# A change to a kernel

A Trainium2 kernel in raw Bass for eight cores. Each change is traced through the code before it is run; then its result is given, and at the end why.

## The inputs

From the reference program:

~~~python
kernel_name = 'mk_seq_preln_d1_jaxref_4096_ecf172'
def setup_inputs(seed: int = 0):
    np.random.seed(seed)
    _w = jnp.asarray
    def _L0_attn_setup():
        import jax, jax.numpy as jnp
        import numpy as np
        B, S, D_IN = (2, 2048, 4096)
        D_OUT, N_HEADS, N_KV = (4096, 32, 8)
        HEAD_DIM = D_OUT // N_HEADS
        GROUP = N_HEADS // N_KV
        CTX = 4096
        ROPE_BASE = 10000.0
        def precompute_rope(head_dim, theta_base, context_length):
            inv_freq = 1.0 / theta_base ** (jnp.arange(0, head_dim, 2, dtype=jnp.float32) / head_dim)
            pos = jnp.arange(context_length, dtype=jnp.float32)
            angles = pos[:, None] * inv_freq[None, :]
            angles = jnp.concatenate([angles, angles], axis=1)
            return (jnp.cos(angles), jnp.sin(angles))
        def compute_rope(x, cos, sin):
            s, hd = (x.shape[2], x.shape[3])
            x1, x2 = (x[..., :hd // 2], x[..., hd // 2:])
            rotated = jnp.concatenate([-x2, x1], axis=-1)
            c = cos[:s][None, None]
            si = sin[:s][None, None]
            return x * c + rotated * si
        key = jax.random.key(seed)
        kx, kq, kk, kv, ko = jax.random.split(key, 5)
        scale = 0.02
        x = jax.random.normal(kx, (B, S, D_IN), dtype=jnp.float32)
        Wq = jax.random.normal(kq, (D_IN, D_OUT), dtype=jnp.float32) * scale
        Wk = jax.random.normal(kk, (D_IN, N_KV * HEAD_DIM), dtype=jnp.float32) * scale
        Wv = jax.random.normal(kv, (D_IN, N_KV * HEAD_DIM), dtype=jnp.float32) * scale
        Wo = jax.random.normal(ko, (D_OUT, D_OUT), dtype=jnp.float32) * scale
        cos, sin = precompute_rope(HEAD_DIM, ROPE_BASE, CTX)
        return {'x': x, 'Wq': Wq, 'Wk': Wk, 'Wv': Wv, 'Wo': Wo, 'cos': cos, 'sin': sin}
    _L0_attn_in = _L0_attn_setup()
    def _L0_ffn_setup():
        import jax, jax.numpy as jnp
        import numpy as np
        key = jax.random.key(seed)
        k = jax.random.split(key, 6)
        x = jax.random.normal(k[0], (4, 2048, 4096), jnp.float32)
        W = jax.random.normal(k[1], (4096, 4096), jnp.float32) * 0.02
        bias = jax.random.normal(k[2], (4096,), jnp.float32) * 0.02
        A = jax.random.normal(k[3], (16, 16, 4096), jnp.float32) * 0.02
        Bf = jax.random.normal(k[4], (16, 4096, 16), jnp.float32) * 0.02
        coeffs = jax.random.uniform(k[5], (16,), jnp.float32)
        scales = jnp.full((16,), 0.5, jnp.float32)
        return {'x': x, 'W': W, 'bias': bias, 'A': A, 'Bf': Bf, 'coeffs': coeffs, 'scales': scales}
    _L0_ffn_in = _L0_ffn_setup()
    _d = {
        "L0_attn_x": _L0_attn_in["x"],
        "L0_attn_Wq": _L0_attn_in["Wq"],
        "L0_attn_Wk": _L0_attn_in["Wk"],
        "L0_attn_Wv": _L0_attn_in["Wv"],
        "L0_attn_Wo": _L0_attn_in["Wo"],
        "L0_attn_cos": _L0_attn_in["cos"],
        "L0_attn_sin": _L0_attn_in["sin"],
        "L0_ffn_W": _L0_ffn_in["W"],
        "L0_ffn_bias": _L0_ffn_in["bias"],
        "L0_ffn_A": _L0_ffn_in["A"],
        "L0_ffn_Bf": _L0_ffn_in["Bf"],
        "L0_ffn_coeffs": _L0_ffn_in["coeffs"],
        "L0_ffn_scales": _L0_ffn_in["scales"],
    }
    _x0 = _d["L0_attn_x"]
    _d["L0_attn_x"] = jax.random.normal(jax.random.fold_in(jax.random.key(seed), 1), (8, 2048, 4096), dtype=_x0.dtype)
    del _x0
    return _d
~~~

## The kernel

This version passes the check below. Parts that the changes do not touch are left out, as marked.

~~~python
import math
from contextlib import ExitStack
import numpy as np
import ml_dtypes
import concourse.bass as bass
import concourse.mybir as mybir
from concourse.bass_utils import run_bass_kernel_spmd
F32 = mybir.dt.float32
BF16 = mybir.dt.bfloat16
AF = mybir.ActivationFunctionType
ALU = mybir.AluOpType
AX = mybir.AxisListType
S = 2048
D = 4096
HALF = 1024
NH = 32
NKV = 8
HD = 128
NKC = 32
RSQ = 1.0 / math.sqrt(HD)
EPS = 1e-5
LIFT = 35.0
TINY = 1.0e-18
WO, LORA, FFN, NT = 48, 80, 82, 114
NU = 2 * NT
SEM_NAMES = (
    "cid", "ctri", "csm", "cm", "wrow", "wx", "wxe",
    "w0", "w1", "w2", "xt0", "xt1", "xt2", "xt3", "xtb", "nr", "bs", "la", "lb", "lr", "rs", "xn", "lt", "lc",
    "cs", "sn", "ud", "pf", "t2", "qk", "sqd", "nm", "mx", "mq", "mkx", "mkr", "lk", "hk", "eb", "nb",
    "vt", "vc", "ks0", "ks1", "kl0", "kl1", "sc", "ex", "mk", "av", "da", "dn", "oc", "ln", "rb", "cx",
    "xl0", "xl1", "xl2", "xl3", "xs0", "xs1", "xb", "sw", "ax", "aq",
    "st", "smn", "sm2", "sv", "rr", "fold", "ss", "sb", "xa", "bf0", "bf1", "xf0", "xf1",
    "f2", "ot", "out0", "out1",
)
def unit_order(H):
    if H == 0:
        head = [(0, 0), (1, 0), (2, 0), (0, 1), (1, 1), (2, 1)]
    else:
        head = [(t, b) for t in range(3) for b in (0, 1)]
    return head + [(t, b) for t in range(3, NT) for b in (0, 1)]
USEQ = {(H, t, b): NU * H + i for H in (0, 1) for i, (t, b) in enumerate(unit_order(H))}
ROPE = {u: i for i, u in enumerate(u for u in USEQ if u[1] < WO and u[1] % 6 != 1)}
ROPE_UNITS = list(ROPE)
VNUM = {u: i for i, u in enumerate(u for u in USEQ if u[1] < WO and u[1] % 6 == 1)}
V_UNITS = list(VNUM)
def q_tile(h):
    return 6 * (h // 4) + 2 + h % 4
class Step:
    def __init__(self, H, h, j, pieces, diag, first, final):
        self.H, self.h, self.j = H, h, j
        self.pieces, self.diag, self.first, self.final = pieces, diag, first, final
        self.unit = 64 * H + 2 * h + j
        self.cols = max(c + 512 - q for _, c, q in pieces)
def steps_of(H, h, j):
    n = 4 * (2 * H + j)
    out = [Step(H, h, j, [(n, 0, 0), (n + 1, 512, 128)], 512, True, False),
           Step(H, h, j, [(n + 2, 0, 256), (n + 3, 256, 384)], 256, False, n == 0)]
    return out + [Step(H, h, j, [(k, 0, 0), (k + 1, 512, 0)], None, False, k == n - 2) for k in range(0, n, 2)]
STEPS = [st for H in (0, 1) for h in range(NH) for j in (0, 1) for st in steps_of(H, h, j)]
STEP_END = {}
DIAG = {}
SUMS = [0]
for _n, _st in enumerate(STEPS):
    STEP_END[_st.unit] = _n + 1
    if _st.diag:
        DIAG[_n] = len(DIAG)
    SUMS.append(SUMS[-1] + (3 if _st.diag and _st.final else 2))
def dense_order(H):
    out = []
    for t, b in unit_order(H):
        if t != WO:
            out += [(t, b, kc) for kc in range(NKC)]
        elif b == 0:
            out += [(t, 0, kc) for kc in range(28)] + [(t, 1, kc) for kc in range(28)]
            out += [(t, 0, kc) for kc in range(28, 32)] + [(t, 1, kc) for kc in range(28, 32)]
    return out
def score_places(H):
    base = 0 if H == 0 else STEP_END[63]
    at = {}
    for h in range(NH):
        g, i = divmod(h, 4)
        if g < 6:
# ... lines 83 to 94 left out
class Plan:
    def __init__(self):
        self.after = ({}, {})
        self.vec, self.act, self.pool, self.sync = [], [], [], []
        self.slots = []
        self.dbank = []
        self.pend = []
        self.n = 0
        self.t = 0.0
        self.hk_at = {}
        self.half_ctx = {}
        self.av_at = 0.0
        self.wait_hk = {}
        self.ln_first()
        for H in (0, 1):
            self.half(H)
        for lst in (self.vec, self.act, self.pool, self.sync):
            lst.sort(key=lambda e: e[:2])
    def put(self, lst, t, *what):
        self.n += 1
        lst.append((t, self.n, what))
    def later(self, t, *what):
        self.n += 1
        self.pend.append((t, self.n, what))
        self.pend.sort()
    def ln_tile(self, i, t0):
        for p in range(4):
            self.put(self.vec, t0 + 1.3 * p, "lnst", i, p)
        self.put(self.act, t0 + 5.3, "lnr", i)
        if i >= 8:
            self.put(self.vec, t0 + 6.6, "lnm", i)
        for p in range(4):
            if i < 8:
                self.put(self.vec, t0 + 5.9 + 0.1 * p, "lnx", i, p)
            else:
                self.put(self.act, t0 + 7.0 + 1.2 * p, "lnx", i, p)
        self.later(t0 + 8.5 if i < 8 else t0 + 14.0, "lntr", i, 0)
        self.later(t0 + 10.2 if i < 8 else t0 + 15.2, "lntr", i, 1)
    def ln_first(self):
        for i in range(8):
            if i >= 4:
                self.put(self.sync, 9.0 * (i - 3) + 9.0, "xld", i)
            self.ln_tile(i, 9.0 * (i + 1))
        self.put(self.vec, 50.0, "sneg", 0)
        self.later(100.0, "wexp")
    def emit(self, H, pos, what):
        kind = what[0]
        self.after[H].setdefault(pos, []).append(what)
        t = self.t
        if kind == "score":
            n = what[1]
            st = STEPS[n]
            self.slots.append(what)
            self.t = t = t + 0.216 * sum(512 - q for _, _, q in st.pieces) / 512
            self.put(self.act, t + 0.3, "exp", n)
            if st.diag:
                self.put(self.pool, t + 1.6, "mask", n)
            self.put(self.vec, t + (2.6 if st.diag else 1.7), "dsum", n)
            if st.final:
                self.later(t + (5.6 if st.diag else 4.4), "den", st.unit)
            self.av_at = max(self.av_at + 0.01, t + (3.8 if st.diag else 3.0))
            self.later(self.av_at, "av", n)
        elif kind == "av":
            n = what[1]
            st = STEPS[n]
            self.t = t = t + 0.216 * sum(512 - q for _, _, q in st.pieces) / 512
            if st.final:
                self.put(self.act, t + 0.2, "ocopy", st.unit)
                self.ctx_when_both(st.unit, t + 1.0)
                h = st.h
                if h == 27 and st.j == 1:
                    for i in range(4):
                        self.put(self.sync, t + 1.0, "xl", 64 * H + i)
                if H == 1 and h % 4 == 3 and h < 24 and st.j == 1:
                    self.put(self.sync, t + 1.0, "kl", h // 4 + 2)
        elif kind == "den":
            unit = what[1]
            self.dbank.append(what)
            self.t = t = t + 0.216
            self.put(self.act, t + 0.3, "rb", unit)
            self.ctx_when_both(unit, t + 2.0)
        elif kind == "norm":
            k = what[1]
            H, tile, b = ROPE_UNITS[k]
            g, m = divmod(tile, 6)
            self.dbank.append(what)
            self.t = t = t + 0.216
            self.put(self.vec, t + 0.3, "nmax", k)
            if m == 0 and b == 1:
                self.put(self.vec, t + 0.35, "mkr", H, g)
                self.put(self.act, t + 1.5, "hk", H, g)
                self.hk_at[H, g] = t + 1.5
                for unit, g2 in self.wait_hk.pop((H, g), []):
                    self.put(self.act, t + 1.6, "eb", unit, g2)
                    self.put(self.vec, t + 2.5, "nb", unit)
            elif m >= 2:
                unit = 64 * H + 2 * (4 * g + m - 2) + b
                if (H, g) in self.hk_at:
                    t = max(t, self.hk_at[H, g])
                    self.put(self.act, t + 1.6, "eb", unit, g)
                    self.put(self.vec, t + 2.5, "nb", unit)
                else:
                    self.wait_hk.setdefault((H, g), []).append((unit, g))
        elif kind == "vtr":
            self.dbank.append(what)
            self.t = t = t + 0.4
            self.put(self.act, t + 0.3, "vcopy", what[1])
        elif kind == "lntr":
            self.slots.append(what)
            self.t = t = t + 1.2
            self.put(self.act, t + 0.2, "lcopy", what[1], what[2])
            if what[1:] == (15, 1):
                self.put(self.sync, t + 1.0, "cs", 1)
                self.put(self.vec, t + 9.0, "sneg", 1)
        elif kind == "stat":
            self.slots.append(what)
            self.t = t = t + 1.8
            self.put(self.act, t + 0.2, "smn", what[1])
            self.put(self.vec, t + 1.1, "sv", what[1])
            self.put(self.act, t + 2.6, "srr", what[1])
        elif kind == "ssum":
            self.slots.append(what)
            self.t = t = t + 0.2
            self.put(self.act, t + 0.3, "scopy", what[1])
        elif kind == "wexp":
            self.dbank.append(what)
            self.t = t = t + 0.2
            self.put(self.act, t + 0.3, "wexpc")
    def ctx_when_both(self, unit, t):
        if unit in self.half_ctx:
            self.ctx_t = max(t, self.half_ctx.pop(unit))
            self.put(self.vec, self.ctx_t, "ctx", unit)
        else:
            self.half_ctx[unit] = t
    def unit_begin(self, H, tile, b):
        t = self.t
        if H == 0 and LORA <= tile + 1 < NT:
            self.put(self.vec, t + 2.6, "fold", tile + 1, b)
            if b == 1:
                self.later(t + 8.0, "ssum", tile + 1)
    def unit_end(self, H, tile, b):
        t, pl = self.t, self.put
        u = (H, tile, b)
        if u in ROPE:
            k = ROPE[u]
            pl(self.vec, t + 0.1, "rope1", k)
            pl(self.vec, t + 2.2, "rope2", k)
            pl(self.act, t + 3.2, "sq", k)
            self.later(t + 5.0, "norm", k)
            if H == 0 and tile % 6 == 0 and b == 1:
                pl(self.sync, t + 4.0, "kspill", tile // 6)
        elif u in VNUM:
            pl(self.vec, t + 0.1, "vev", VNUM[u])
            self.later(t + 1.6, "vtr", VNUM[u])
            if H == 0 and b == 1:
                pl(self.sync, t + 4.0, "vspill", tile // 6)
        elif tile < LORA:
            i = 64 * H + 2 * (tile - WO) + b
            pl(self.vec, t + 0.1, "xp", i)
            pl(self.vec, t + 0.9, "ax", i)
            pl(self.act, t + 0.9, "xb", i)
            pl(self.act, t + 1.5, "wsq", i)
            pl(self.vec, t + 2.3, "aq", i)
            pl(self.sync, t + 0.9, "xst", i)
            if 2 * (tile - WO) + b < 60:
                pl(self.sync, t + 1.0, "xl", i + 4)
            if tile == LORA - 1:
                self.later(t + 3.6, "stat", 2 * H + b)
                if b == 1:
                    pl(self.sync, t + 3.0, "xf", 64 * H)
                    pl(self.sync, t + 3.1, "xf", 64 * H + 1)
                    pl(self.pool, t + 0.3, "bload", 32 * H)
                    pl(self.pool, t + 0.3, "bload", 32 * H + 1)
                    if H == 0:
                        self.ln_second(t)
        elif tile < FFN:
            pl(self.vec, t + 0.1, "xa", H, tile - LORA, b)
        else:
            i = 64 * H + 2 * (tile - FFN) + b
            pl(self.vec, t + 0.1, "ffn", i)
            pl(self.sync, t + 2.5, "ost", i)
            if i % 64 < 62:
                pl(self.sync, t + 2.6, "xf", i + 2)
        if b == 1:
            w = NT * H + tile + 3
            if w < 2 * NT:
                pl(self.pool, t + 0.05, "wload", w)
            if FFN <= tile < NT - 2:
                pl(self.pool, t + 0.06, "bload", 32 * H + tile - FFN + 2)
    def ln_second(self, t):
        self.put(self.sync, t + 2.5, "xld", 8)
        for i in range(8, 16):
            t0 = t + 24.0 + 56.0 * (i - 8)
            self.ln_tile(i, t0)
            if i < 15:
                self.put(self.sync, t0 + 12.5, "xld", i + 1)
            else:
                self.put(self.sync, t0 + 12.5, "kl", 0)
                self.put(self.sync, t0 + 12.6, "kl", 1)
    def ready(self, H, pos):
        while self.pend and self.pend[0][0] <= self.t:
            self.emit(H, pos, self.pend.pop(0)[2])
    def until(self, H, pos, what):
        while any(e[2] == what for e in self.pend):
            t, _, done = self.pend.pop(0)
            self.t = max(self.t, t)
            self.emit(H, pos, done)
    def half(self, H):
        places = score_places(H)
        for pos, (tile, b, kc) in enumerate(dense_order(H)):
            if H == 0 and kc == 0 and (tile, b) == (0, 0):
                self.until(H, -1, ("lntr", 3, 1))
            if H == 0 and kc == 0 and (tile, b) == (0, 1):
                self.until(H, pos - 1, ("lntr", 7, 1))
            if (tile, b, kc) == (WO, 0, 28):
                self.until(H, pos - 1, ("den", 64 * H + 63))
                self.t = max(self.t, self.ctx_t + 1.0)
            if kc == 0:
                self.unit_begin(H, tile, b)
            self.t += 0.216
            if kc == NKC - 1:
                if tile >= FFN:
                    self.t += 0.432
                self.unit_end(H, tile, b)
            for n in places.get(pos, ()):
                self.emit(H, pos, ("score", n))
            self.ready(H, pos)
PLAN = Plan()
DBANK_BEFORE = dict(zip(PLAN.dbank[1:], PLAN.dbank))
SLOT_OF = {}
for _n, _w in enumerate(PLAN.slots):
    SLOT_OF[_w] = _n
class B:
    def __init__(self):
# ... lines 329 to 331 left out
        self.x_tm = ap(nc.dram_tensor("x_tm", [S, D], F32, kind="ExternalInput"))
        self.x_b = ap(nc.dram_tensor("x_b", [32, 4, 128, 512], F32, kind="ExternalInput"))
        self.wt = ap(nc.dram_tensor("wt", [NT, 128, D], F32, kind="ExternalInput"))
        self.bft = ap(nc.dram_tensor("bft", [32, 128, 256], F32, kind="ExternalInput"))
        self.cosT = ap(nc.dram_tensor("cosT", [HD, S], F32, kind="ExternalInput"))
        self.sinT = ap(nc.dram_tensor("sinT", [HD, S], F32, kind="ExternalInput"))
        self.bias2d = ap(nc.dram_tensor("bias2d", [128, 32], F32, kind="ExternalInput"))
        self.coef = ap(nc.dram_tensor("coef", [16, 1], F32, kind="ExternalInput"))
        self.scal = ap(nc.dram_tensor("scal", [16, 1], F32, kind="ExternalInput"))
        self.emat = ap(nc.dram_tensor("emat", [16, 256], F32, kind="ExternalInput"))
        self.identc = ap(nc.dram_tensor("identc", [128, 128], F32, kind="ExternalInput"))
        self.tric = ap(nc.dram_tensor("tric", [128, 2, 128], F32, kind="ExternalInput"))
        self.k_sp = ap(nc.dram_tensor("k_sp", [NKV, 128, HALF], BF16, kind="Internal"))
        self.v_sp = ap(nc.dram_tensor("v_sp", [NKV, 128, HALF], BF16, kind="Internal"))
        self.xprime = ap(nc.dram_tensor("xprime", [32, 4, 128, 512], F32, kind="Internal"))
        self.out_b = ap(nc.dram_tensor("out_b", [32, 4, 128, 512], F32, kind="ExternalOutput"))
        st = ExitStack()
        E = st.enter_context
        sb = lambda name, shape, dt: E(nc.sbuf_tensor(name, shape, dt))
# ... lines 351 to 386 left out
        self.RS = sb("RS", [128, 2], F32)
        self.NMR = sb("NMR", [128, 2], F32)
        self.PS = E(nc.psum_tensor("PS", [128, 4096], F32))
        self.s = {n: E(nc.semaphore("s_" + n)) for n in SEM_NAMES}
        block = E(nc.Block())
        block.sync(self.sync_program)
        block.gpsimd(self.gpsimd_program)
        block.tensor(self.tensor_program)
# ... lines 395 to 397 left out
    def ln_arena(self, H):
        return self.RA if H == 0 else self.RB
    def ctx_arena(self, H):
        return self.RB if H == 0 else self.RA
    def col(self, region, kc, b):
        return region[:, kc * 1024 + b * 512:kc * 1024 + (b + 1) * 512]
    def pbank(self, u):
        return self.PS[:, (u % 2) * 512:(u % 2 + 1) * 512]
    def slot(self, what):
        i = SLOT_OF[what] % 2
        return self.PS[:, 1024 * (i + 1):1024 * (i + 2)]
    def obank(self):
        return self.PS[:, 3072:3584]
    def dbank(self):
        return self.PS[:, 3584:4096]
    def trig(self, H):
        return self.X0 if H == 0 else self.X1
    def qhead(self, H, h):
        q = (self.X1 if H == 0 else self.X0)[:, :].bitcast(BF16)
        return q[:, (h % 4) * 1024:(h % 4 + 1) * 1024]
    def kfm(self, g):
        return self.KV[:, g % 2, 0:2048]
    def vtok(self, g, kt):
        return self.KV[:, g % 2, 2048 + kt * 128:2048 + (kt + 1) * 128]
    def estep(self, n):
        return self.ER[:, (n % 4) * 1024:(n % 4 + 1) * 1024]
    def xtile(self, i):
        if i < 8:
            return self.RB[:, (i % 4) * 8192:(i % 4 + 1) * 8192].bitcast(F32)
        return self.KV[:, :, :].rearrange("p a b -> p (a b)").bitcast(F32)
    def xnorm(self, i):
        if i < 8:
            return self.KV[:, 1, :]
        return self.X1[:, :].bitcast(BF16)
    def xin(self, i):
        return self.KV[:, 0, (i % 4) * 1024:(i % 4 + 1) * 1024].bitcast(F32)
    def wsq(self):
        return self.SQ[:, :, :].rearrange("p a b -> p (a b)").bitcast(F32)
    def acc(self, H, which, b):
        return self.trig(H)[:, which * 1024 + b * 512:which * 1024 + (b + 1) * 512]
    def xa(self, ec, b):
        return self.ER[:, ec * 1024 + b * 512:ec * 1024 + (b + 1) * 512]
    def bfw(self, d, ec):
        o = 2048 + (d % 2) * 256 + ec * 128
        return self.ER[:, o:o + 128]
    def stmp(self):
        return self.ER[:, 2560:2816].bitcast(F32)
    def sync_program(self, sp):
# ... lines 446 to 453 left out
        sp.dma_start(self.BIAS[:, :], self.bias2d).then_inc(s["csm"], 16)
        for _, _, (kind, *a) in PLAN.sync:
            if kind == "xld":
                self.sync_x(sp, *a)
            elif kind == "cs":
# ... lines 459 to 466 left out
                self.sync_residual(sp, *a)
            elif kind == "xst":
                self.sync_xprime_out(sp, *a)
            elif kind == "xf":
                self.sync_xprime_in(sp, *a)
            else:
                self.sync_out(sp, *a)
        sp.wait_ge(s["out0"], 16 * 64)
        sp.wait_ge(s["out1"], 16 * 64)
    def sync_x(self, sp, i):
        s = self.s
        if i < 8:
            sp.wait_ge(s["xn"], 4 * (i - 3))
            sem = s["xt%d" % (i % 4)]
        else:
            if i == 8:
                sp.wait_ge(s["pf"], USEQ[0, LORA - 1, 1] + 1)
                sp.wait_ge(s["ks0"], 32 * 4)
                sp.wait_ge(s["ks1"], 32 * 4)
            else:
                sp.wait_ge(s["xn"], 4 * i)
            sem = s["xtb"]
        sp.dma_start(self.xtile(i), self.x_tm[i * 128:(i + 1) * 128, :]).then_inc(sem, 16)
    def sync_trig(self, sp, H):
        s = self.s
        if H == 1:
            sp.wait_ge(s["lt"], 32)
        c = self.trig(H)
        sp.dma_start(c[:, 0:1024], self.cosT[:, H * HALF:(H + 1) * HALF]).then_inc(s["cs"], 16)
        sp.dma_start(c[:, 1024:2048], self.sinT[:, H * HALF:(H + 1) * HALF]).then_inc(s["cs"], 16)
    def sync_k_out(self, sp, g):
        s = self.s
        sp.wait_ge(s["qk"], ROPE[0, 6 * g, 1] + 1)
        sp.dma_start(self.k_sp[g], self.kfm(g)[:, 0:1024]).then_inc(s["ks%d" % (g % 2)], 16)
    def sync_v_out(self, sp, g):
        s = self.s
        sp.wait_ge(s["vc"], 2 * g + 2)
        sp.dma_start(self.v_sp[g], self.KV[:, g % 2, 2048:3072]).then_inc(s["ks%d" % (g % 2)], 16)
    def sync_kv_in(self, sp, g):
        s = self.s
        if g == 0:
            sp.wait_ge(s["xn"], 64)
        if g >= 2:
            sp.wait_ge(s["av"], STEP_END[64 + 8 * (g - 2) + 7])
        sp.dma_start(self.kfm(g)[:, 0:1024], self.k_sp[g]).then_inc(s["kl%d" % (g % 2)], 16)
        sp.dma_start(self.KV[:, g % 2, 2048:3072], self.v_sp[g]).then_inc(s["kl%d" % (g % 2)], 16)
    def sync_residual(self, sp, i):
        s = self.s
        H, r = divmod(i, 64)
        if r < 4:
            sp.wait_ge(s["av"], STEP_END[64 * H + 55])
            if H == 0:
                sp.wait_ge(s["ks0"], 32 * 4)
        else:
            sp.wait_ge(s["pf"], USEQ[H, WO + (r - 4) // 2, r % 2] + 1)
        sp.dma_start(self.xin(i), self.x_b[r // 2, 2 * H + r % 2]).then_inc(s["xl%d" % (i % 4)], 16)
    def sync_xprime_out(self, sp, i):
        s = self.s
        H, r = divmod(i, 64)
        sp.wait_ge(s["pf"], USEQ[H, WO + r // 2, r % 2] + 1)
        sp.dma_start(self.xprime[r // 2, 2 * H + r % 2], self.TT[:, i % 2, :]).then_inc(s["xs%d" % (i % 2)], 16)
    def sync_xprime_in(self, sp, i):
        s = self.s
        H, r = divmod(i, 64)
        if r < 2:
            sp.wait_ge(s["xs%d" % r], 16 * 32 * (H + 1))
            sp.wait_ge(s["cx"], 64 * (H + 1))
        else:
            sp.wait_ge(s["ot"], i - 1)
        sp.dma_start(self.RC[:, i % 2, :], self.xprime[r // 2, 2 * H + r % 2]).then_inc(s["xf%d" % (i % 2)], 16)
    def sync_out(self, sp, i):
        s = self.s
        H, r = divmod(i, 64)
        sp.wait_ge(s["ot"], i + 1)
        sp.dma_start(self.out_b[r // 2, 2 * H + r % 2], self.TT[:, i % 2, :]).then_inc(s["out%d" % (i % 2)], 16)
    def gpsimd_program(self, po):
        s = self.s
        po.dma_start(self.IDB[:, :], self.identc).then_inc(s["cid"], 16)
        self.pool_weights(po, 0)
        po.wait_ge(s["xt3"], 16)
        self.pool_weights(po, 1)
        po.wait_ge(s["xt0"], 32)
        self.pool_weights(po, 2)
        po.dma_start(self.TRI[:, :, :], self.tric).then_inc(s["ctri"], 16)
# ... lines 551 to 557 left out
    def pool_weights(self, po, w):
        s = self.s
        if w >= 3:
            H, t = divmod(w - 3, NT)
            po.wait_ge(s["ud"], USEQ[H, t, 1] + 1)
            if H == 0 and t >= LORA:
                po.wait_ge(s["fold"], 2 * (t - LORA) + 2)
        dst = self.WS[:, w % 3, :, :].rearrange("p k c -> p (k c)")
        po.dma_start(dst, self.wt[w % NT]).then_inc(s["w%d" % (w % 3)], 16)
    def pool_lora(self, po, i):
        s = self.s
        H, d = divmod(i, 32)
        if d >= 2:
            po.wait_ge(s["ud"], USEQ[H, FFN + d - 2, 1] + 1)
        else:
            po.wait_ge(s["cx"], 64 * (H + 1))
        o = 2048 + (d % 2) * 256
        po.dma_start(self.ER[:, o:o + 256], self.bft[d]).then_inc(s["bf%d" % (d % 2)], 16)
    def pool_mask(self, po, n):
        s = self.s
        if DIAG[n] == 0:
            po.wait_ge(s["ctri"], 16)
        gap = STEPS[n].diag
        e = self.estep(n)[:, 0:2 * gap].rearrange("p (r c) -> p r c", r=2)[:, :, 0:128]
        po.wait_ge(s["ex"], n + 1)
        po.tensor_tensor(e, e, self.TRI[:, :, :], ALU.mult).then_inc(s["mk"], 1)
    def tensor_program(self, pe):
        s = self.s
        pe.wait_ge(s["cid"], 16)
        for H in (0, 1):
            self.tensor_between(pe, H, -1)
            for pos, (t, b, kc) in enumerate(dense_order(H)):
                self.tensor_dense(pe, H, t, b, kc)
                self.tensor_between(pe, H, pos)
    def tensor_between(self, pe, H, pos):
        for kind, *a in PLAN.after[H].get(pos, ()):
            if kind == "score":
                self.tensor_scores(pe, *a)
# ... lines 596 to 611 left out
    def tensor_dense(self, pe, H, t, b, kc):
        s = self.s
        u, w = USEQ[H, t, b], NT * H + t
        if kc == 0:
# ... lines 616 to 618 left out
            if t == 0:
                pe.wait_ge(s["lc"], 8 * (b + 1) if H == 0 else 32)
            if t == FFN:
                pe.wait_ge(s["xa"], 4 * H + 3 + b)
# ... lines 623 to 637 left out
    def slot_free(self, pe, what):
        s = self.s
        n = SLOT_OF[what] - 2
        if n < 0:
            return
        kind, *a = PLAN.slots[n]
        if kind == "score":
            pe.wait_ge(s["ex"], a[0] + 1)
        elif kind == "lntr":
            pe.wait_ge(s["lc"], 2 * a[0] + a[1] + 1)
        elif kind == "stat":
            pe.wait_ge(s["sv"], a[0] + 1)
        else:
            pe.wait_ge(s["sb"], a[0] - LORA + 1)
    def dbank_free(self, pe, what):
        s = self.s
        kind, *a = DBANK_BEFORE.get(what, (None,))
        if kind == "den":
            pe.wait_ge(s["ln"], a[0] + 1)
        elif kind == "norm":
            pe.wait_ge(s["mx"], a[0] + 1)
        elif kind == "vtr":
            pe.wait_ge(s["vc"], a[0] + 1)
        elif kind == "wexp":
            pe.wait_ge(s["wxe"], 1)
    def tensor_scores(self, pe, n):
        s, st = self.s, STEPS[n]
        H, h, j, g = st.H, st.h, st.j, st.h // 4
        if st.first:
            pe.wait_ge(s["qk"], max(ROPE[H, q_tile(h), j], ROPE[H, 6 * g, j]) + 1)
            if H == 1 and h % 4 == 0 and j == 0:
                pe.wait_ge(s["kl%d" % (g % 2)], 32 * (g // 2 + 1))
        self.slot_free(pe, ("score", n))
# ... lines 671 to 675 left out
    def tensor_av(self, pe, n):
        s, st = self.s, STEPS[n]
        H, h, j, g = st.H, st.h, st.j, st.h // 4
        if st.first:
            pe.wait_ge(s["vc"], VNUM[H, 6 * g + 1, j] + 1)
            if st.unit >= 1:
                pe.wait_ge(s["oc"], st.unit)
        if st.diag:
            pe.wait_ge(s["mk"], DIAG[n] + 1)
        else:
            pe.wait_ge(s["ex"], n + 1)
        e = self.estep(n)
        for i, (kt, c, q0) in enumerate(st.pieces):
            first, final = st.first and i == 0, st.final and i == 1
            part = e[:, c:c + 512 - q0]
            mm = pe.matmul(self.obank()[:, q0:512], self.vtok(g, kt), part, start=first, stop=final)
        mm.then_inc(s["av"], 1)
    def tensor_den(self, pe, unit):
        s = self.s
        pe.wait_ge(s["da"], SUMS[STEP_END[unit]])
        self.dbank_free(pe, ("den", unit))
        pe.matmul(self.dbank(), self.ONES2[:, :], self.ACCB[:, unit % 2, :],
                  start=True, stop=True).then_inc(s["dn"], 1)
    def tensor_norm(self, pe, k):
        s = self.s
        if k == 0:
            pe.wait_ge(s["cm"], 4)
        pe.wait_ge(s["sqd"], k + 1)
        self.dbank_free(pe, ("norm", k))
        pe.matmul(self.dbank(), self.ONES2[:, :], self.SQ[:, k % 2, :],
                  start=True, stop=True).then_inc(s["nm"], 1)
    def tensor_v(self, pe, v):
        s = self.s
        pe.wait_ge(s["pf"], USEQ[V_UNITS[v]] + 1)
        self.dbank_free(pe, ("vtr", v))
        ps = self.dbank().bitcast(BF16)
        for i in range(4):
            mm = pe.transpose(ps[:, i * 128:(i + 1) * 128], self.VS[:, i * 128:(i + 1) * 128],
                              self.IDB[:, :])
        mm.then_inc(s["vt"], 1)
    def tensor_ln(self, pe, i, part):
        s = self.s
        pe.wait_ge(s["xn"], 4 * i + 2 * part + 2)
        self.slot_free(pe, ("lntr", i, part))
        ps, xn = self.slot(("lntr", i, part)).bitcast(BF16), self.xnorm(i)
        for k in range(16):
            c = (16 * part + k) * 128
            mm = pe.transpose(ps[:, k * 128:(k + 1) * 128], xn[:, c:c + 128], self.IDB[:, :])
        mm.then_inc(s["lt"], 1)
    def tensor_stat(self, pe, i):
        s = self.s
        H, b = divmod(i, 2)
        pe.wait_ge(s["aq"], 64 * H + 63 + b)
        self.slot_free(pe, ("stat", i))
        ps = self.slot(("stat", i))
        pe.matmul(ps[:, 0:512], self.ONESD[:, :], self.acc(H, 0, b), start=True, stop=True)
        pe.matmul(ps[:, 512:1024], self.ONESD[:, :], self.acc(H, 1, b),
                  start=True, stop=True).then_inc(s["st"], 1)
    def tensor_wsum(self, pe, t):
        s = self.s
        pe.wait_ge(s["fold"], 2 * (t - LORA) + 2)
        self.slot_free(pe, ("ssum", t))
        pe.matmul(self.slot(("ssum", t))[:, 0:1], self.stmp(), self.ONE1[:, :],
                  start=True, stop=True).then_inc(s["ss"], 1)
    def tensor_wexp(self, pe):
        s = self.s
        pe.wait_ge(s["wrow"], 1)
        self.dbank_free(pe, ("wexp",))
        ps, em = self.dbank(), self.RC[0:16, 0, 0:256]
        pe.matmul(ps[:, 0:1], em[:, 0:128], self.WROW[:, :], start=True, stop=True)
        pe.matmul(ps[:, 1:2], em[:, 128:256], self.WROW[:, :], start=True, stop=True).then_inc(s["wx"], 1)
    def vector_program(self, ve):
# ... lines 748 to 751 left out
        ve.memset(self.EPSC[:, :], EPS).then_inc(s["cm"], 1)
        for _, _, (kind, *a) in PLAN.vec:
            if kind == "lnst":
                self.vector_ln_stats(ve, *a)
            elif kind == "lnx":
                self.vector_ln_norm(ve, *a)
            elif kind == "lnm":
                self.vector_ln_shift(ve, *a)
            elif kind == "sneg":
                self.vector_trig(ve, *a)
            elif kind == "rope1":
# ... lines 763 to 791 left out
    def vector_ln_stats(self, ve, i, p):
        s, xt = self.s, self.xtile(i)
        if p == 0:
            if i < 8:
                ve.wait_ge(s["xt%d" % (i % 4)], 16 * (i // 4 + 1))
            else:
                ve.wait_ge(s["xtb"], 16 * (i - 7))
        for c in (2 * p, 2 * p + 1):
            bn = ve.bn_stats(self.BST[:, i % 2, c, :], xt[:, c * 512:(c + 1) * 512])
        bn.then_inc(s["bs"], 1)
        if p == 3:
            ve.wait_ge(s["bs"], 5 * i + 4)
            if i >= 2:
                ve.wait_ge(s["rs"], i - 1)
            ve.bn_aggr(self.MV[:, i % 2, :], self.BST[:, i % 2, :, :]).then_inc(s["bs"], 1)
    def vector_ln_norm(self, ve, i, p):
        s, xt, xn = self.s, self.xtile(i), self.xnorm(i)
        c = slice(p * 1024, (p + 1) * 1024)
        ve.wait_ge(s["rs"], i + 1)
        if i >= 1:
            ve.wait_ge(s["lt"], 2 * (i - 1) + p // 2 + 1)
        ve.tensor_scalar(xn[:, c], xt[:, c], self.MV[:, i % 2, 0:1], self.RS[:, i % 2:i % 2 + 1],
                         ALU.subtract, ALU.mult).then_inc(s["xn"], 1)
    def vector_ln_shift(self, ve, i):
        s = self.s
        ve.wait_ge(s["rs"], i + 1)
        if i >= 10:
            ve.wait_ge(s["xn"], 4 * (i - 1))
        ve.tensor_scalar(self.NMR[:, i % 2:i % 2 + 1], self.MV[:, i % 2, 0:1], self.RS[:, i % 2:i % 2 + 1],
                         -1.0, ALU.mult, ALU.mult).then_inc(s["nr"], 1)
    def vector_trig(self, ve, H):
        s = self.s
        sn = self.trig(H)[0:64, 1024:2048]
        ve.wait_ge(s["cs"], 32 * (H + 1))
        ve.tensor_scalar_mul(sn, sn, -1.0).then_inc(s["sn"], 1)
        if H == 0:
            ve.wait_ge(s["csm"], 64)
            ve.tensor_mul(self.WROW[:, :], self.CS16[:, 0:1], self.CS16[:, 1:2]).then_inc(s["wrow"], 1)
    def vector_rope_products(self, ve, k):
        s = self.s
        H, t, b = ROPE_UNITS[k]
# ... lines 833 to 839 left out
        if k >= 1:
            ve.wait_ge(s["qk"], k)
        if t == 0 and b == 0:
            ve.wait_ge(s["sn"], H + 1)
            if H == 1:
# ... lines 845 to 849 left out
    def vector_rope_sum(self, ve, k):
        s = self.s
        H, t, b = ROPE_UNITS[k]
        g, m = divmod(t, 6)
        if m == 0:
            dst = self.kfm(g)[:, H * 1024 + b * 512:H * 1024 + (b + 1) * 512]
            if b == 0 and g >= 2:
                ve.wait_ge(s["av"], STEP_END[64 * H + 8 * (g - 2) + 7])
                if H == 0:
                    ve.wait_ge(s["ks%d" % (g % 2)], 32 * (g // 2))
            if H == 0 and g == 1 and b == 0:
                ve.wait_ge(s["lt"], 16)
        else:
            h = 4 * g + m - 2
            dst = self.qhead(H, h)[:, b * 512:(b + 1) * 512]
            if b == 0 and h >= 4:
                ve.wait_ge(s["sc"], STEP_END[64 * H + 2 * (h - 4) + 1])
        ve.wait_ge(s["pf"], USEQ[H, t, b] + 1)
        ve.tensor_add(dst, self.TT[:, 0, :], self.TT[:, 1, :]).then_inc(s["qk"], 1)
    def vector_v(self, ve, v):
        s = self.s
        u = USEQ[V_UNITS[v]]
        ve.wait_ge(s["ud"], u + 1)
        if v >= 1:
            ve.wait_ge(s["vt"], v)
        ve.tensor_copy(self.VS[:, :], self.pbank(u)).then_inc(s["pf"], 1)
    def vector_norm_max(self, ve, k):
        s = self.s
        H, t, b = ROPE_UNITS[k]
# ... lines 879 to 893 left out
    def vector_key_max(self, ve, H, g):
        s = self.s
        ve.wait_ge(s["mx"], ROPE[H, 6 * g, 1] + 1)
        if 8 * H + g > 0:
            ve.wait_ge(s["hk"], 8 * H + g)
        ve.tensor_reduce(self.MK1[:, :], self.MKC[:, g, 0:2 * H + 2], AX.X, ALU.max).then_inc(s["mkx"], 1)
        ve.wait_ge(s["mkx"], 8 * H + g + 1)
        ve.tensor_scalar_max(self.MK1[:, :], self.MK1[:, :], TINY).then_inc(s["mkr"], 1)
    def vector_bound(self, ve, unit):
        s, c = self.s, slice(unit % 16, unit % 16 + 1)
        ve.wait_ge(s["eb"], unit + 1)
        if unit >= 16:
            ve.wait_ge(s["ex"], STEP_END[unit - 16])
        ve.tensor_scalar(self.NEGB[:, c], self.EB[:, c], -RSQ, LIFT, ALU.mult, ALU.add).then_inc(s["nb"], 1)
    def vector_sum_e(self, ve, n):
        s, st, e = self.s, STEPS[n], self.estep(n)
# ... lines 910 to 934 left out
    def vector_ctx(self, ve, unit):
        s = self.s
        H, r = divmod(unit, 64)
        ve.wait_ge(s["oc"], unit + 1)
        ve.wait_ge(s["rb"], unit + 1)
        ve.tensor_mul(self.col(self.ctx_arena(H), r // 2, r % 2), self.OC[:, unit % 2, :],
                      self.RC[:, unit % 2, :]).then_inc(s["cx"], 1)
    def vector_xprime(self, ve, i):
        s = self.s
        H, r = divmod(i, 64)
# ... lines 945 to 954 left out
    def vector_sum_x(self, ve, i):
        s = self.s
        H, r = divmod(i, 64)
        a = self.acc(H, 0, r % 2)
        ve.wait_ge(s["pf"], USEQ[H, WO + r // 2, r % 2] + 1)
        if r < 2:
            ve.tensor_copy(a, self.TT[:, i % 2, :]).then_inc(s["ax"], 1)
        else:
            ve.wait_ge(s["ax"], i - 1)
            ve.tensor_add(a, a, self.TT[:, i % 2, :]).then_inc(s["ax"], 1)
    def vector_sum_sq(self, ve, i):
        s = self.s
        H, r = divmod(i, 64)
        a = self.acc(H, 1, r % 2)
        ve.wait_ge(s["sw"], i + 1)
        if r < 2:
            ve.tensor_copy(a, self.wsq()).then_inc(s["aq"], 1)
        else:
            ve.wait_ge(s["aq"], i - 1)
            ve.tensor_add(a, a, self.wsq()).then_inc(s["aq"], 1)
    def vector_var(self, ve, i):
        s = self.s
        H, b = divmod(i, 2)
        mn = self.acc(H, 0, b)
        ve.wait_ge(s["cx"], 64 * (H + 1))
        if b == 1:
            ve.wait_ge(s["sv"], i)
        ve.wait_ge(s["smn"], i + 1)
        ve.tensor_mul(self.OC[:, 0, :], mn, mn).then_inc(s["sm2"], 1)
        ve.wait_ge(s["sm2"], i + 1)
        ve.tensor_sub(self.acc(H, 1, b), self.slot(("stat", i))[:, 512:1024],
                      self.OC[:, 0, :]).then_inc(s["sv"], 1)
    def vector_fold(self, ve, t, part):
        s, c = self.s, slice(64 * part, 64 * (part + 1))
        ve.wait_ge(s["w%d" % (t % 3)], 16 * (t // 3 + 1))
        if t > LORA:
            ve.wait_ge(s["ss"], t - LORA)
        ve.tensor_reduce(self.stmp()[:, c], self.WS[:, t % 3, :, c].rearrange("p k c -> p c k"),
                         AX.X, ALU.add).then_inc(s["fold"], 1)
# ... lines 994 to 1009 left out
        H, r = divmod(i, 64)
# ... lines 1011 to 1032 left out
    def scalar_program(self, ac):
        s = self.s
        ac.wait_ge(s["cm"], 4)
        for _, _, (kind, *a) in PLAN.act:
            if kind == "lnr":
                self.scalar_ln_scale(ac, *a)
            elif kind == "lnx":
                self.scalar_ln_norm(ac, *a)
            elif kind == "lcopy":
# ... lines 1042 to 1063 left out
                self.scalar_rstd(ac, *a)
            elif kind == "scopy":
                self.scalar_wsum(ac, *a)
            else:
                ac.wait_ge(s["wx"], 1)
                ac.copy(self.WEXP[:, :], self.dbank()[:, 0:2]).then_inc(s["wxe"], 1)
    def scalar_ln_scale(self, ac, i):
        s = self.s
        ac.wait_ge(s["bs"], 5 * i + 5)
        if i >= 1:
            ac.wait_ge(s["rs"], i)
        if i >= 2:
            ac.wait_ge(s["xn"], 4 * (i - 1))
        ac.activation(self.LV[:, :], self.MV[:, i % 2, 1:2], AF.Ln, bias=self.EPSC[:, :]).then_inc(s["la"], 1)
        ac.wait_ge(s["la"], i + 1)
        ac.activation(self.RS[:, i % 2:i % 2 + 1], self.LV[:, :], AF.Exp, scale=-0.5).then_inc(s["rs"], 1)
    def scalar_ln_norm(self, ac, i, p):
        s, c = self.s, slice(p * 1024, (p + 1) * 1024)
        ac.wait_ge(s["nr"], i - 7)
        if i >= 9:
            ac.wait_ge(s["lt"], 2 * (i - 1) + p // 2 + 1)
        ac.activation(self.xnorm(i)[:, c], self.xtile(i)[:, c], AF.Identity, bias=self.NMR[:, i % 2:i % 2 + 1],
                      scale=self.RS[:, i % 2:i % 2 + 1]).then_inc(s["xn"], 1)
    def scalar_ln_copy(self, ac, i, part):
        s = self.s
        H, r = divmod(i, 8)
        dst = self.ln_arena(H)[:, :].rearrange("p (k t) -> p k t", k=32)
        dst = dst[:, 16 * part:16 * (part + 1), r * 128:(r + 1) * 128]
        src = self.slot(("lntr", i, part)).bitcast(BF16).rearrange("p (k t) -> p k t", k=16)
        ac.wait_ge(s["lt"], 2 * i + part + 1)
        ac.copy(dst, src).then_inc(s["lc"], 1)
    def scalar_square(self, ac, k):
        s = self.s
        H, t, b = ROPE_UNITS[k]
        g, m = divmod(t, 6)
        if m == 0:
            src = self.kfm(g)[:, H * 1024 + b * 512:H * 1024 + (b + 1) * 512]
        else:
            src = self.qhead(H, 4 * g + m - 2)[:, b * 512:(b + 1) * 512]
        ac.wait_ge(s["qk"], k + 1)
        if k >= 2:
            ac.wait_ge(s["nm"], k - 1)
        ac.activation(self.SQ[:, k % 2, :], src, AF.Square).then_inc(s["sqd"], 1)
    def scalar_key_bound(self, ac, H, g):
        s = self.s
        ac.wait_ge(s["mkr"], 8 * H + g + 1)
        if 8 * H + g > 0:
            ac.wait_ge(s["hk"], 8 * H + g)
        ac.activation(self.LK[:, :], self.MK1[:, :], AF.Ln).then_inc(s["lk"], 1)
        ac.wait_ge(s["lk"], 8 * H + g + 1)
        ac.mul(self.HK[:, g:g + 1], self.LK[:, :], 0.5).then_inc(s["hk"], 1)
    def scalar_bound(self, ac, unit, g):
# ... lines 1116 to 1120 left out
        if unit >= 1:
            ac.wait_ge(s["eb"], unit)
        ac.activation(self.LQ[:, :], self.MQ[:, c], AF.Ln).then_inc(s["lb"], 1)
        ac.wait_ge(s["lb"], unit + 1)
        ac.activation(self.EB[:, c], self.LQ[:, :], AF.Exp, bias=self.HK[:, g:g + 1],
                      scale=0.5).then_inc(s["eb"], 1)
    def scalar_v(self, ac, v):
        s = self.s
        H, t, b = V_UNITS[v]
        g = t // 6
        kt = 8 * H + 4 * b
        dst = self.KV[:, g % 2, 2048 + kt * 128:2048 + (kt + 4) * 128]
        if b == 0 and g >= 2:
            ac.wait_ge(s["av"], STEP_END[64 * H + 8 * (g - 2) + 7])
            if H == 0:
                ac.wait_ge(s["ks%d" % (g % 2)], 32 * (g // 2))
        if H == 1 and g == 0 and b == 0:
            ac.wait_ge(s["xn"], 64)
        ac.wait_ge(s["vt"], v + 1)
        ac.copy(dst, self.dbank().bitcast(BF16)[:, 0:512]).then_inc(s["vc"], 1)
    def scalar_exp(self, ac, n):
        s, st = self.s, STEPS[n]
        c = st.unit % 16
        if st.first:
            ac.wait_ge(s["nb"], st.unit + 1)
        if n >= 4:
            ac.wait_ge(s["av"], n - 3)
            ac.wait_ge(s["da"], SUMS[n - 3])
        ac.wait_ge(s["sc"], n + 1)
        ac.activation(self.estep(n)[:, 0:st.cols], self.slot(("score", n))[:, 0:st.cols], AF.Exp,
                      bias=self.NEGB[:, c:c + 1], scale=RSQ).then_inc(s["ex"], 1)
    def scalar_o(self, ac, unit):
        s = self.s
        if unit >= 2:
            ac.wait_ge(s["cx"], unit - 1)
        if unit == 64:
            ac.wait_ge(s["ot"], 64)
        ac.wait_ge(s["av"], STEP_END[unit])
        ac.copy(self.OC[:, unit % 2, :], self.obank()).then_inc(s["oc"], 1)
    def scalar_recip(self, ac, unit):
# ... lines 1161 to 1170 left out
        ac.wait_ge(s["ln"], unit + 1)
        ac.activation(rc, rc, AF.Exp, scale=-1.0).then_inc(s["rb"], 1)
    def scalar_xprime(self, ac, i):
        s = self.s
        H, r = divmod(i, 64)
        ac.wait_ge(s["pf"], USEQ[H, WO + r // 2, r % 2] + 1)
        ac.copy(self.col(self.ln_arena(H), r // 2, r % 2), self.TT[:, i % 2, :]).then_inc(s["xb"], 1)
    def scalar_xsquare(self, ac, i):
        s = self.s
        if i >= 1:
            ac.wait_ge(s["aq"], i)
        ac.activation(self.wsq(), self.TT[:, i % 2, :], AF.Square).then_inc(s["sw"], 1)
    def scalar_mean(self, ac, i):
        s = self.s
        H, b = divmod(i, 2)
        ac.wait_ge(s["st"], i + 1)
        ac.mul(self.acc(H, 0, b), self.slot(("stat", i))[:, 0:512], -1.0).then_inc(s["smn"], 1)
    def scalar_rstd(self, ac, i):
        s = self.s
        H, b = divmod(i, 2)
        v = self.acc(H, 1, b)
        ac.wait_ge(s["sv"], i + 1)
        ac.activation(v, v, AF.Ln, bias=self.EPSC[:, :]).then_inc(s["lr"], 1)
        ac.wait_ge(s["lr"], i + 1)
        ac.activation(v, v, AF.Exp, scale=-0.5).then_inc(s["rr"], 1)
    def scalar_wsum(self, ac, t):
        s = self.s
        ac.wait_ge(s["ss"], t - LORA + 1)
        ac.copy(self.STAB[:, t - LORA:t - LORA + 1], self.slot(("ssum", t))[:, 0:1]).then_inc(s["sb"], 1)
def _consts():
    tric = np.zeros((128, 2, 128), dtype=np.float32)
    tric[:, :, :] = (np.arange(128)[:, None] <= np.arange(128)[None, :])[:, None, :]
    emat = np.zeros((16, 256), dtype=np.float32)
    for p in range(128):
        emat[p // 16, p] = 1.0
        emat[8 + p // 16, 128 + p] = 1.0
    identc = np.eye(128, dtype=np.float32)
    return tric, emat, identc
def _tiles(w):
    n = w.shape[1] // 128
    return w.reshape(32, 128, n, 128).transpose(2, 1, 0, 3).reshape(n, 128, D)
# ... lines 1212 to 1247 left out
~~~

## The check

Each version is built for the chip and then run in the instruction-level simulator with its race detector on. The run must end, and the outputs must be finite and agree with the reference within bounds. A version can fail by a data race, a semaphore race, a deadlock, NaN or inf, wrong values, a read of memory that it has not written, or a refusal by the build. The simulator fills memory that was never written with NaN and refuses most reads of bytes that still belong to an earlier tile.

## Change 1, to the kernel above

~~~diff
--- before.py
+++ after.py
@@ -25,7 +25,7 @@
 NU = 2 * NT
 SEM_NAMES = (
     "cid", "ctri", "csm", "cm", "wrow", "wx", "wxe",
-    "w0", "w1", "w2", "xt0", "xt1", "xt2", "xt3", "xtb", "nr", "bs", "la", "lb", "lr", "rs", "xn", "lt", "lc",
+    "w0", "w1", "w2", "xt0", "xt1", "xt2", "xt3", "xtb", "nr", "bs", "la", "lb", "lr", "rs", "xn", "xm", "lt", "lc",
     "cs", "sn", "ud", "pf", "t2", "qk", "sqd", "nm", "mx", "mq", "mkx", "mkr", "lk", "hk", "eb", "nb",
     "vt", "vc", "ks0", "ks1", "kl0", "kl1", "sc", "ex", "mk", "av", "da", "dn", "oc", "ln", "rb", "cx",
     "xl0", "xl1", "xl2", "xl3", "xs0", "xs1", "xb", "sw", "ax", "aq",
@@ -104,6 +104,7 @@
         self.hk_at = {}
         self.half_ctx = {}
         self.av_at = 0.0
+        self.bank_at = 0.0
         self.wait_hk = {}
         self.ln_first()
         for H in (0, 1):
@@ -121,21 +122,23 @@
         for p in range(4):
             self.put(self.vec, t0 + 1.3 * p, "lnst", i, p)
         self.put(self.act, t0 + 5.3, "lnr", i)
-        if i >= 8:
+        if i < 8:
+            self.put(self.vec, t0 + 5.8, "lnm", i)
+            for p in (0, 1):
+                self.put(self.vec, t0 + 5.9 + 0.1 * p, "lnx", i, p)
+                self.put(self.act, t0 + 6.0 + 0.1 * p, "lnx", i, p + 2)
+        else:
             self.put(self.vec, t0 + 6.6, "lnm", i)
-        for p in range(4):
-            if i < 8:
-                self.put(self.vec, t0 + 5.9 + 0.1 * p, "lnx", i, p)
-            else:
+            for p in range(4):
                 self.put(self.act, t0 + 7.0 + 1.2 * p, "lnx", i, p)
-        self.later(t0 + 8.5 if i < 8 else t0 + 14.0, "lntr", i, 0)
-        self.later(t0 + 10.2 if i < 8 else t0 + 15.2, "lntr", i, 1)
+        self.later(t0 + 8.0 if i < 8 else t0 + 18.0, "lntr", i, 0)
+        self.later(t0 + 9.2 if i < 8 else t0 + 21.0, "lntr", i, 1)
     def ln_first(self):
         for i in range(8):
             if i >= 4:
-                self.put(self.sync, 9.0 * (i - 3) + 9.0, "xld", i)
-            self.ln_tile(i, 9.0 * (i + 1))
-        self.put(self.vec, 50.0, "sneg", 0)
+                self.put(self.sync, 7.5 * (i - 3) + 9.0, "xld", i)
+            self.ln_tile(i, 7.5 * (i + 1) + (0.0 if i < 4 else 6.0))
+        self.put(self.vec, 36.0, "sneg", 0)
         self.later(100.0, "wexp")
     def emit(self, H, pos, what):
         kind = what[0]
@@ -151,7 +154,7 @@
                 self.put(self.pool, t + 1.6, "mask", n)
             self.put(self.vec, t + (2.6 if st.diag else 1.7), "dsum", n)
             if st.final:
-                self.later(t + (5.6 if st.diag else 4.4), "den", st.unit)
+                self.later(t + (5.0 if st.h == NH - 1 else 9.0), "den", st.unit)
             self.av_at = max(self.av_at + 0.01, t + (3.8 if st.diag else 3.0))
             self.later(self.av_at, "av", n)
         elif kind == "av":
@@ -240,7 +243,7 @@
             pl(self.vec, t + 0.1, "rope1", k)
             pl(self.vec, t + 2.2, "rope2", k)
             pl(self.act, t + 3.2, "sq", k)
-            self.later(t + 5.0, "norm", k)
+            self.later(t + (5.0 if tile == WO - 1 else 7.5), "norm", k)
             if H == 0 and tile % 6 == 0 and b == 1:
                 pl(self.sync, t + 4.0, "kspill", tile // 6)
         elif u in VNUM:
@@ -292,8 +295,14 @@
                 self.put(self.sync, t0 + 12.5, "kl", 0)
                 self.put(self.sync, t0 + 12.6, "kl", 1)
     def ready(self, H, pos):
-        while self.pend and self.pend[0][0] <= self.t:
-            self.emit(H, pos, self.pend.pop(0)[2])
+        for e in [e for e in self.pend if e[0] <= self.t]:
+            one_bank = e[2][0] in ("den", "norm", "vtr", "wexp")
+            if one_bank and self.t < self.bank_at:
+                continue
+            self.pend.remove(e)
+            self.emit(H, pos, e[2])
+            if one_bank:
+                self.bank_at = self.t + 2.4
     def until(self, H, pos, what):
         while any(e[2] == what for e in self.pend):
             t, _, done = self.pend.pop(0)
@@ -476,7 +485,8 @@
     def sync_x(self, sp, i):
         s = self.s
         if i < 8:
-            sp.wait_ge(s["xn"], 4 * (i - 3))
+            sp.wait_ge(s["xn"], 2 * (i - 3))
+            sp.wait_ge(s["xm"], 2 * (i - 3))
             sem = s["xt%d" % (i % 4)]
         else:
             if i == 8:
@@ -484,7 +494,7 @@
                 sp.wait_ge(s["ks0"], 32 * 4)
                 sp.wait_ge(s["ks1"], 32 * 4)
             else:
-                sp.wait_ge(s["xn"], 4 * i)
+                sp.wait_ge(s["xm"], 16 + 4 * (i - 8))
             sem = s["xtb"]
         sp.dma_start(self.xtile(i), self.x_tm[i * 128:(i + 1) * 128, :]).then_inc(sem, 16)
     def sync_trig(self, sp, H):
@@ -505,7 +515,7 @@
     def sync_kv_in(self, sp, g):
         s = self.s
         if g == 0:
-            sp.wait_ge(s["xn"], 64)
+            sp.wait_ge(s["xm"], 48)
         if g >= 2:
             sp.wait_ge(s["av"], STEP_END[64 + 8 * (g - 2) + 7])
         sp.dma_start(self.kfm(g)[:, 0:1024], self.k_sp[g]).then_inc(s["kl%d" % (g % 2)], 16)
@@ -715,7 +725,12 @@
         mm.then_inc(s["vt"], 1)
     def tensor_ln(self, pe, i, part):
         s = self.s
-        pe.wait_ge(s["xn"], 4 * i + 2 * part + 2)
+        if i >= 8:
+            pe.wait_ge(s["xm"], 16 + 4 * (i - 8) + 2 * part + 2)
+        elif part == 0:
+            pe.wait_ge(s["xn"], 2 * i + 2)
+        else:
+            pe.wait_ge(s["xm"], 2 * i + 2)
         self.slot_free(pe, ("lntr", i, part))
         ps, xn = self.slot(("lntr", i, part)).bitcast(BF16), self.xnorm(i)
         for k in range(16):
@@ -803,6 +818,8 @@
             ve.wait_ge(s["bs"], 5 * i + 4)
             if i >= 2:
                 ve.wait_ge(s["rs"], i - 1)
+                ve.wait_ge(s["nr"], i - 1)
+                ve.wait_ge(s["xn"], min(16, 2 * (i - 1)))
             ve.bn_aggr(self.MV[:, i % 2, :], self.BST[:, i % 2, :, :]).then_inc(s["bs"], 1)
     def vector_ln_norm(self, ve, i, p):
         s, xt, xn = self.s, self.xtile(i), self.xnorm(i)
@@ -815,8 +832,8 @@
     def vector_ln_shift(self, ve, i):
         s = self.s
         ve.wait_ge(s["rs"], i + 1)
-        if i >= 10:
-            ve.wait_ge(s["xn"], 4 * (i - 1))
+        if i >= 2:
+            ve.wait_ge(s["xm"], 2 * (i - 1) if i < 10 else 16 + 4 * (i - 9))
         ve.tensor_scalar(self.NMR[:, i % 2:i % 2 + 1], self.MV[:, i % 2, 0:1], self.RS[:, i % 2:i % 2 + 1],
                          -1.0, ALU.mult, ALU.mult).then_inc(s["nr"], 1)
     def vector_trig(self, ve, H):
@@ -1073,17 +1090,19 @@
         if i >= 1:
             ac.wait_ge(s["rs"], i)
         if i >= 2:
-            ac.wait_ge(s["xn"], 4 * (i - 1))
+            ac.wait_ge(s["xn"], min(16, 2 * (i - 1)))
+            ac.wait_ge(s["nr"], i - 1)
+            ac.wait_ge(s["xm"], 2 * (i - 1) if i < 10 else 16 + 4 * (i - 9))
         ac.activation(self.LV[:, :], self.MV[:, i % 2, 1:2], AF.Ln, bias=self.EPSC[:, :]).then_inc(s["la"], 1)
         ac.wait_ge(s["la"], i + 1)
         ac.activation(self.RS[:, i % 2:i % 2 + 1], self.LV[:, :], AF.Exp, scale=-0.5).then_inc(s["rs"], 1)
     def scalar_ln_norm(self, ac, i, p):
         s, c = self.s, slice(p * 1024, (p + 1) * 1024)
-        ac.wait_ge(s["nr"], i - 7)
-        if i >= 9:
+        ac.wait_ge(s["nr"], i + 1)
+        if i >= 1 and i != 8:
             ac.wait_ge(s["lt"], 2 * (i - 1) + p // 2 + 1)
         ac.activation(self.xnorm(i)[:, c], self.xtile(i)[:, c], AF.Identity, bias=self.NMR[:, i % 2:i % 2 + 1],
-                      scale=self.RS[:, i % 2:i % 2 + 1]).then_inc(s["xn"], 1)
+                      scale=self.RS[:, i % 2:i % 2 + 1]).then_inc(s["xm"], 1)
     def scalar_ln_copy(self, ac, i, part):
         s = self.s
         H, r = divmod(i, 8)
@@ -1135,7 +1154,7 @@
             if H == 0:
                 ac.wait_ge(s["ks%d" % (g % 2)], 32 * (g // 2))
         if H == 1 and g == 0 and b == 0:
-            ac.wait_ge(s["xn"], 64)
+            ac.wait_ge(s["xm"], 48)
         ac.wait_ge(s["vt"], v + 1)
         ac.copy(dst, self.dbank().bitcast(BF16)[:, 0:512]).then_inc(s["vc"], 1)
     def scalar_exp(self, ac, n):
~~~

### Trace

1. Hunks in order.
 - New semaphore `xm`; new plan field `bank_at`.
 - `ln_tile`: for i < 8, normalise parts 0 and 1 run on Vector and parts 2 and 3 on Scalar, with `lnm` for every tile. Transposes are re-timed; `ln_first` spacing becomes 7.5.
 - `den` delay becomes 9.0 (5.0 for head 31); `norm` becomes 7.5 (5.0 for tile 47).
 - `ready` skips one-bank work (`den`, `norm`, `vtr`, `wexp`) until `bank_at`.
 - `sync_x`, `sync_kv_in`, `tensor_ln`, `scalar_v`: waits recounted on `xn`/`xm`.
 - `bn_aggr`, `vector_ln_shift`, `scalar_ln_scale`, `scalar_ln_norm`: waits on `MV`, `RS` and `NMR` reuse.

2. Semaphore totals. Vector raises `xn` twice per tile for tiles 0..7, total 16. Scalar raises `xm` twice per tile for 0..7 (16), then four times per tile for 8..15, total 48. The printed waits never exceed these: `min(16, 2 * (i - 1))` caps `xn`, and `xm` peaks at 48 in `sync_kv_in` and `scalar_v`. Each semaphore has one raising engine, and the Trainium skill calls the Vector and Scalar queues strict FIFO. One more name is small against the 256 hardware semaphores on the core, of which some are reserved.

3. Does each transpose see its columns? Part 0 of tile i covers columns 0..2047, which are p = 0, 1, and waits `xn >= 2 * i + 2`: i = 0 gives 2, i = 7 gives 16. Part 1 covers p = 2, 3 and waits `xm >= 2 * i + 2`, the same numbers. For i = 8 the values are 18 and 20; for i = 15, 46 and 48. All match.

4. Overwriting `xnorm` before it is transposed. Vector p = 0, 1 waits `lt >= 2 * (i - 1) + 1`, the first transpose of the previous tile. Scalar p = 2, 3 waits `2 * (i - 1) + 2`, the second. Tile 8 skips this because it moves to `X1`; its load waits `pf` through tile 79, after the query heads have been used. Ordered.

5. Reloading the input. Tile 4 waits `xn >= 2` and `xm >= 2`, so both halves of tile 0 are read; tile 7 waits 8 and 8, tile 3. Tile 9 waits `xm >= 20`, the end of tile 8; tile 15 waits 44, the end of tile 14. The statistics reads come earlier through `bs`, `rs`, `nr`. Closed.

6. Is `MV[:, i % 2]` free at `bn_aggr`? Its readers for tile i - 2 are Scalar's Ln, Vector's `lnm`, and Vector's normalise. The waits are `rs >= i - 1`, `nr >= i - 1` and `xn >= 2 * (i - 1)`. At i = 2 these are 1, 1, 2, all of tile 0; at i = 9 they are 8, 8, 16. For i >= 10 the `xn` reader no longer exists.

7. `RS` and `NMR`. Scalar writes `RS` for i after `xn`, `nr` and its own `xm` cover tile i - 2: i = 2 gives 2, 1, 2; i = 9 gives 16, 8, 16; i = 10 gives 16, 9, 20. `vector_ln_shift` uses the same `xm` counts for `NMR`. Reading `RS` in `scalar_ln_norm` is covered because `nr >= i + 1` follows a wait on `rs >= i + 1`. The same-engine read-after-write therefore has a semaphore behind it.

8. Can the first layer norm lock up by queue order? For tile 1, t0 = 15: Vector has statistics 15.0 to 18.9, `lnm` 20.8, normalise 20.9 and 21.0; Scalar has `lnr` 20.3, normalise 21.0 and 21.1. `lnr` needs only Vector's aggregate, `lnm` only `lnr`, Scalar's normalise only `lnm` and tile 0's transposes. Tile 0's copies sit at about 16.9 and 18.1 on Scalar, ahead. Around tile 4 (t0 = 43.5), `rope1` 0 enters near 47.4, but of the layer norm its dense unit waits only `lc >= 8`. No cycle appears.

9. Early `sneg` at 36 and `wexp`. `sneg` waits only the table and small loads; the initial trig load is in lines not shown. `RC` slot 0 holds `emat` until `wexp`. Tensor reaches the end of unit (2, 1) near 97, and a first `den` needs scores plus 9.0, beyond 100, so `wexp` should precede it.

10. Does `ready` reorder work wrongly? Bank order is recorded at emission, so `DBANK_BEFORE` stays consistent for mixed kinds. A swap within one kind would matter: a skipped item can be overtaken if other emissions advance `self.t`. Norms are due about 6.9 apart and a hold lasts 2.4, so norms keep order. Scores and context products are not held and keep order through `av_at`.

11. Could `den` 62 (5.0) fall due before `den` 61 (9.0)? That needs their final scores less than 4 apart. In half 0, unit 62 has two steps. In half 1 it has six steps. The exact positions come from `score_places`, partly left out, so this cannot be completed.

12. Does the later `den` block `ACCB`? In half 1, unit u + 2 begins at least seven steps after u's final; at about 2.3 per step for most heads, a delay of 9.0 to 11.4 is about four to five steps. An exp is held by `da` only four steps behind, which leaves room. The lines of `vector_sum_e` are left out.

13. Does the later `norm` put `eb` behind an `exp` on Scalar that needs it? `norm` at 7.5, a possible hold of 2.4 and 1.6 to `eb` give about 11.7 after the unit, under one tile. Tile 47, whose head has the least room, keeps 5.0. Score positions are again not shown; no printed line puts an exp first.

14. Remaining waits on `xn`. Rope, vector and scalar bodies partly left out cannot be checked for an old count; in print, every old `xn` constant above 16 was replaced. For the keys of half 1, `lc >= 32` before dense tile 0 orders reuse of `KV` too.

15. Weighing. The riskiest new access is Scalar reading `RS` and `NMR` while Vector shares the tile; `nr >= i + 1` and the `xm` wait in `vector_ln_shift` close it. What remains is a deadlock from re-timed `den` or `norm` against unseen score positions, possible but not shown. The forecast is a pass.

Verdict before the run: it passes the check (chance of passing: 73 in 100).

### Result

The version passed the check. It also gave the right result on a Trainium2 chip.

## Why change 1 passed

A near version deadlocked:

~~~text
DeadlockException: Deadlock detected!
simulate(): machine quiescent with 5 timeline(s) still parked — deadlock:
  Core 0: DVE waits for an instruction of its own.
  Core 0: DVE is stuck at I-24551 (EventSemaphore, just before kernel.py:864): s_sn (Sem126) is 0 and must be >= 1. DVE I-24567 (TensorScalarPtr, kernel.py:843) would add 1, but comes 16 instructions after this wait, on the same engine; 1 more instruction would add to it.
[cut]
~~~

From that version to this one:

~~~diff
--- before.py
+++ after.py
@@ -139,5 +139,5 @@
                 self.put(self.sync, 7.5 * (i - 3) + 9.0, "xld", i)
             self.ln_tile(i, 7.5 * (i + 1) + (0.0 if i < 4 else 6.0))
-        self.put(self.vec, 50.0, "sneg", 0)
+        self.put(self.vec, 36.0, "sneg", 0)
         self.later(100.0, "wexp")
     def emit(self, H, pos, what):
@@ -244,5 +244,5 @@
             pl(self.vec, t + 2.2, "rope2", k)
             pl(self.act, t + 3.2, "sq", k)
-            self.later(t + 7.5, "norm", k)
+            self.later(t + (5.0 if tile == WO - 1 else 7.5), "norm", k)
             if H == 0 and tile % 6 == 0 and b == 1:
                 pl(self.sync, t + 4.0, "kspill", tile // 6)
~~~

The place most easily broken is the Vector queue's order at the start of half 0. `vector_rope_products` holds `ve.wait_ge(s["sn"], H + 1)` when `t == 0 and b == 0`, and only `vector_trig` raises `sn`, on the same engine. So in `PLAN.vec` `sneg` must sort before the first `rope1`.

The change brings that first rope forward. Tile 3 now has t0 = 30. Its second `lntr` is due at 39.2 and ends at 40.4. After 32 products of 0.216 the unit ends near 47.31, and `rope1` sorts at 47.41. `self.put(self.vec, 36.0, "sneg", 0)` is ahead of it.

The near version kept 50.0, which is after 47.41. Its message shows exactly this: DVE waits for `s_sn`, which is 0 and must be >= 1, while I-24567, which would add 1, comes 16 instructions after the wait on the same engine. In the kernel before the change, tile 3 had t0 = 36, and both `lntr` of tile 4, due at 53.5 and 55.2, fell inside the first unit, so the first `rope1` sorted near 56.8 and 50.0 was early enough.

The deciding rule comes from the code and the message, with the Trainium skill's strict FIFO for VectorE. The recounted `xn` and `xm` waits protect the split normalisation.

The trace in hindsight. The forecast was right. Steps 2 to 7 recount correctly and close the split of the normalisation between Vector and Scalar.

The decisive order was only half drawn. Step 8 has `rope1` "near 47.4" and step 9 has `sneg` at 36, but neither sets 36 against 47.4, nor names the wait on `sn` that ties them.

Step 10 is false in "Norms are due about 6.9 apart": at tile 47 the delay falls from 7.5 to 5.0, so that gap can be as small as about 4.4, still above the 2.4 hold.

Steps 11, 12 and 13 rest on `score_places` or `vector_sum_e`, partly left out, and step 9 on an unseen table load and a guessed first `den`. The pass settles that no deadlock arises from them in this version.

To carry over. When a change re-times work that a host-side plan sorts into a strict FIFO engine queue, recompute the sort time of each wait whose increment comes from the same engine. Check that the incrementing entry, here `sneg`, still sorts before the waiting one, here the first `rope1`.
